# A change to a kernel

A Trainium2 kernel in raw Bass. Each change is traced through the code before it is run; then its result is given, and at the end why.

## The inputs

From the reference program:

~~~python
kernel_name = 'mk_adaln_ffn_d1_seqx_r8_42eab4'
~~~

The reference program's inputs, by name, type and shape:

~~~text
x: float32 [64, 32, 512]
cond_128: float32 [64, 128]
L0_cond_W0: float32 [128, 128]
L0_cond_b0: float32 [128]
L0_cond_W1: float32 [128, 128]
L0_cond_b1: float32 [128]
L0_cond_W2: float32 [128, 8]
L0_cond_b2: float32 [8]
L0_cond_weight: float32 [8, 32, 32, 1]
L0_cond_bias_k: float32 [8, 32]
L0_ffn_gate_w: float32 [512, 8]
L0_ffn_up_w: float32 [512, 1024]
L0_ffn_down_w: float32 [1024, 512]
L0_ffn_fc1_w: float32 [512, 256]
L0_ffn_fc2_w: float32 [256, 512]
L0_ffn_expert_w: float32 [256, 256]
L0_ffn_ln_gamma: float32 [512]
L0_ffn_ln_beta: float32 [512]
~~~

## The kernel

This version passes the check below. Parts that the changes do not touch are left out, as marked.

~~~python
import concourse.bass as bass
from concourse import mybir
from contextlib import ExitStack
def adaln_ffn_kernel(
    nc: bass.Bass,
    x: bass.AP,
    mlp: bass.AP,
    kernels: bass.AP,
    latents: bass.AP,
    experts: bass.AP,
    up_w: bass.AP,
    down_w: bass.AP,
    affine: bass.AP,
    out: bass.AP,
):
    fp32 = mybir.dt.float32
    f32r = mybir.dt.float32r
    ALU = mybir.AluOpType
    ACT = mybir.ActivationFunctionType
    AX = mybir.AxisListType
    NB, C, HID = x.shape
    K = kernels.shape[0]
    D = mlp.shape[0]
    INT = up_w.shape[1]
    LAT = experts.shape[0]
    NE = latents.shape[1] - LAT
    P = 128
    G = P // C
    NT = NB // G
    TB = 4
    TOK = TB * P
    NBLK = NT // TB
    HC, IC, LC = HID // P, INT // P, LAT // P
    EPS = 1e-5
    GC = 96
    WB = 4
    UPC = INT // 4
    DNC = IC // 4
    UP_BANK = [m % WB for m in range(IC)]
    LAT_BANK = [0, 1]
    GATE_BANK = 2
    MIX_BANK = [3, 0, 2, 3]
    MIX0_BANK = [6, 7, 4, 6]
    TOP_BANK = 1
    x_v = x.rearrange("(n g) c h -> (g c) n h", g=G)
    out_v = out.rearrange("(n g) c h -> (g c) n h", g=G)
    up_v = up_w.rearrange("(k p) n -> p k n", p=P)
    down_v = down_w.rearrange("(k p) n -> p k n", p=P)
    latents_v = latents.rearrange("(k p) n -> p k n", p=P)
    experts_v = experts.rearrange("(k p) n -> p k n", p=P)
    aggb_dram = nc.dram_tensor("aggb_dram", (NB * C,), fp32).ap()
    ctx = ExitStack()
    with ctx:
        def sb(name, shape, dt=fp32):
            return ctx.enter_context(nc.sbuf_tensor(name, shape, dt))
        def sem(name):
            return ctx.enter_context(nc.semaphore(name))
# ... lines 58 to 68 left out
        sq_hi = sb("sq_hi", [P, IC, TOK], f32r)
        sq_lo = sb("sq_lo", [P, IC, TOK], f32r)
# ... lines 71 to 74 left out
        relu_sq = sb("relu_sq", [P, 2, TOK])
        y_buf = sb("y_buf", [P, 2, HID])
# ... lines 77 to 97 left out
        expert_T = experts_sb[:, :, 0:LAT]
        fc2_raw = experts_sb[:, :, LAT:LAT + HID]
        mlp_sb = sb("mlp_sb", [D, mlp.shape[1]])
        cond_T = mlp_sb[:, 0:NB]
        w0_sb = mlp_sb[:, NB:NB + D]
        w1_sb = mlp_sb[:, NB + D:NB + 2 * D]
        w2_sb = mlp_sb[:, NB + 2 * D:NB + 2 * D + K]
        b0_sb = mlp_sb[:, NB + 2 * D + K:NB + 2 * D + K + 1]
        b1_sb = mlp_sb[:, NB + 2 * D + K + 1:NB + 2 * D + K + 2]
        kernels_sb = sb("kernels_sb", [K, kernels.shape[1]])
        weight_sb = kernels_sb[:, 0:C * C]
        bias_sb = kernels_sb[:, C * C:C * C + C]
        b2_sb = kernels_sb[0:1, C * C + C:C * C + C + K]
        hid1 = sb("hid1", [D, NB])
        hid2 = sb("hid2", [D, NB])
        att = sb("att", [NB, K])
        att_T = sb("att_T", [K, NB])
        neg_max = sb("neg_max", [NB, 1])
        exp_sum = sb("exp_sum", [NB, 1])
        exp_inv = sb("exp_inv", [NB, 1])
        att_bias = y_buf[0:K, 0, 0:TOK]
        aggb_rows = sb("aggb_rows", [NB, C])
        gate_sb = experts_sb[0:2 * NE, 0, 0:TOK]
        ident = sb("ident", [P, P])
        pick = sb("pick", [2 * NE, NE])
        ones = sb("ones", [K, P])
        half = sb("half", [P, 1])
        warm = sb("warm", [P, 1])
        ps = ctx.enter_context(nc.psum_tensor("ps", [P, 8, TOK], fp32))
        H1 = ps[:, 4, 64:64 + NB]
        H2 = ps[:, 4, 128:128 + NB]
        LOGIT = ps[0:NB, 4, 192:192 + K]
        ATT_T = ps[0:K, 4, 256:256 + NB]
        IDLE = ps[0:GC, 0, 0:2 * GC]
        AGG_B = ps[:, 1, :]
        AGGB_ROWS = ps[0:NB, 3, 0:C]
        Q = [ps[:, 6, :], ps[:, 7, :]]
        AGG = ps[:, 5, :].rearrange("p (c b) -> p c b", b=NB)
        def agg_src(q, g, tiles):
            return AGG[q * C:(q + 1) * C, :, g:tiles * G:G]
        def agg_part(g, q):
            return agg[g * C:(g + 1) * C, :, q:C:G].rearrange("i n c -> i c n")
        def mix_part(g, q):
            return mix[g * C:(g + 1) * C, :, g * C + q:(g + 1) * C:G].rearrange("i t c -> i c t")
        def shared(t):
            return ps[:, 4 + t % 2, :]
        def routed(t):
            return ps[:, 6 + t % 2, :]
        def last_shared(half):
            return [shared(TB - 1), ps[:, LAT_BANK[0], :]][half][:, 0:HID // 2]
        mlp_loaded = sem("mlp_loaded")
        kernels_loaded = sem("kernels_loaded")
# ... lines 150 to 156 left out
        zeroed = sem("zeroed")
        const_ready = sem("const_ready")
        dve_const = sem("dve_const")
        warmed = sem("warmed")
        h1_done = sem("h1_done")
        gelu_done = sem("gelu_done")
        h2_done = sem("h2_done")
        logit_done = sem("logit_done")
        max_done = sem("max_done")
        exp_done = sem("exp_done")
        inv_done = sem("inv_done")
        att_done = sem("att_done")
        attT_done = sem("attT_done")
        attT_copied = sem("attT_copied")
        agg_done = sem("agg_done")
        q_done = sem("q_done")
        q_hi_ready = sem("q_hi_ready")
        q_lo_ready = sem("q_lo_ready")
        attb_ready = sem("attb_ready")
        aggb_done = sem("aggb_done")
        aggb_copied = sem("aggb_copied")
        rows_done = sem("rows_done")
        rows_copied = sem("rows_copied")
        rows_stored = sem("rows_stored")
# ... lines 181 to 195 left out
        h_ready = sem("h_ready")
# ... lines 197 to 221 left out
        def wait_past(eng, semaphore, value):
            if not (isinstance(value, int) and value == 0):
                eng.wait_ge(semaphore, value)
        block = ctx.enter_context(nc.Block())
        @block.sync
        def _(sp):
            sp.dma_start(mlp_sb[:, :], mlp).then_inc(mlp_loaded, 16)
            sp.dma_start(kernels_sb[:, :], kernels).then_inc(kernels_loaded, 16)
            sp.dma_start(experts_sb[:, :, :], experts_v).then_inc(experts_loaded, 16)
            sp.dma_start(x_cur[:, :, :], x_v[:, 0:TB, :]).then_inc(x_loaded, 16)
            for i in range(4):
                sp.dma_start(up_raw[:, :, i * UPC:(i + 1) * UPC],
                             up_v[:, :, i * UPC:(i + 1) * UPC]).then_inc(up_loaded[i], 16)
            sp.wait_ge(rows_copied, 1)
            sp.dma_start(aggb_dram.rearrange("(b o) -> b o", o=C), aggb_rows[:, :]).then_inc(rows_stored, 16)
            sp.dma_start(latents_sb[:, :, :], latents_v).then_inc(latents_loaded, 16)
            sp.dma_start(affine_sb[:, :, :], affine.partition_broadcast(P)).then_inc(affine_loaded, 16)
            sp.wait_ge(rows_stored, 16)
            sp.dma_start(agg_b[:, TOK:], aggb_dram[TOK:].partition_broadcast(P)).then_inc(aggb_loaded, 16)
            sp.wait_ge(up_hi_ready, 4)
            sp.wait_ge(up_lo_ready, IC)
            for i in range(4):
                sp.dma_start(down_raw[:, i * DNC:(i + 1) * DNC, :],
                             down_v[:, i * DNC:(i + 1) * DNC, :]).then_inc(down_loaded[i], 16)
            def load_next_x(b):
                sp.wait_ge(mix_done, HC * (b + 1))
                sp.wait_ge(xbeta_ready, b + 1)
                sp.dma_start(x_cur[:, :, :], x_v[:, bass.ds((b + 1) * TB, TB), :]).then_inc(x_loaded, 16)
            def store_block(b, tiles=TB):
                for t in range(tiles):
                    sp.wait_ge(final_done, TB * b + t + 1)
                    sp.dma_start(out_v[:, bass.ds(b * TB + t, 1), :],
                                 out_buf[:, t:t + 1, :]).then_inc(stored[t], 16)
            with sp.Fori(0, NBLK - 1) as b:
                load_next_x(b)
                store_block(b)
            store_block(NBLK - 1, TB - 1)
            for half in (0, 1):
                cols = slice(half * HID // 2, (half + 1) * HID // 2)
                sp.wait_ge(final_done, NT + half)
                sp.dma_start(out_v[:, NT - 1:NT, cols], out_buf[:, TB - 1:TB, cols]).then_inc(stored[TB - 1], 16)
            for t in range(TB - 1):
                sp.wait_ge(stored[t], 16 * NBLK)
            sp.wait_ge(stored[TB - 1], 16 * (NBLK + 1))
        @block.gpsimd
        def _(pool):
            nc.gpsimd.memset(ident[:, :], 0.0).then_inc(zeroed, 1)
            nc.gpsimd.memset(pick[:, :], 0.0).then_inc(zeroed, 1)
            pool.wait_ge(zeroed, 2)
            nc.gpsimd.affine_select(out=ident[:, :], in_=ident[:, :], compare_op=ALU.not_equal, fill=1.0,
                                    base=0, pattern=[[-1, P]], channel_multiplier=1).then_inc(const_ready, 1)
            nc.gpsimd.affine_select(out=pick[:, :], in_=pick[:, :], compare_op=ALU.not_equal, fill=1.0,
                                    base=0, pattern=[[-1, NE]], channel_multiplier=1).then_inc(zeroed, 1)
            pool.wait_ge(zeroed, 3)
            nc.gpsimd.affine_select(out=pick[:, :], in_=pick[:, :], compare_op=ALU.not_equal, fill=1.0,
                                    base=-NE, pattern=[[-1, NE]], channel_multiplier=1).then_inc(const_ready, 1)
            nc.gpsimd.memset(mix[:, :, :], 0.0).then_inc(const_ready, 1)
            nc.gpsimd.memset(half[:, :], -0.5).then_inc(const_ready, 1)
            pool.wait_ge(attT_copied, 1)
            nc.gpsimd.tensor_tensor(
                att_bias.rearrange("k (b o) -> k b o", o=C),
                att_T[:, 0:TOK // C].unsqueeze(2).to_broadcast([K, TOK // C, C]),
                bias_sb.unsqueeze(1).to_broadcast([K, TOK // C, C]), ALU.mult).then_inc(attb_ready, 1)
            pool.wait_ge(fc1_hi_ready, 1)
            nc.gpsimd.tensor_tensor(fc1_lo[:, :, :], fc1_raw, fc1_hi[:, :, :].bitcast(fp32),
                                    ALU.subtract).then_inc(fc1_lo_ready, 1)
            pool.wait_ge(gate_hi_ready, 1)
            nc.gpsimd.tensor_tensor(gate_hl[:, :, NE:2 * NE], gate_raw, gate_hl[:, :, 0:NE].bitcast(fp32),
                                    ALU.subtract).then_inc(gate_lo_ready, 1)
            pool.wait_ge(agg_act, 2 * G)
            pool.wait_ge(agg_dve, 2 * G)
            def next_mix(b):
                pool.wait_ge(mix_done, HC * (b + 1))
                pool.wait_ge(xbeta_ready, b + 1)
                for g in range(G):
                    if g > 0:
                        pool.wait_ge(mix_ready, G * b + g)
                    r = slice(g * C, (g + 1) * C)
                    nc.gpsimd.tensor_copy(mix[r, :, r], agg[r, bass.ds((b + 1) * TB, TB), :]).then_inc(mix_ready, 1)
            def x_plus_beta(b):
                pool.wait_ge(x_loaded, 16 * (b + 1))
                wait_past(pool, final_done, TB * b)
                nc.gpsimd.tensor_tensor(x_beta, x_cur[:, :, :],
                                        beta_b.unsqueeze(1).to_broadcast([P, TB, HID]),
                                        ALU.add).then_inc(xbeta_ready, 1)
            def inverse_deviations(b):
                for t in range(TB):
                    pool.wait_ge(mv_done, 2 * (TB * b + t + 1))
                    nc.gpsimd.tensor_tensor(rstd[:, :], mv[:, 1:2], half[:, :], ALU.pow).then_inc(rstd_done, 1)
            pool.wait_ge(affine_loaded, 16)
            pool.wait_ge(down_hi_ready, 2)
            pool.wait_ge(down_lo_ready, 2)
            def pool_block(b):
                x_plus_beta(b)
                next_mix(b)
                pool.wait_ge(mix_ready, G * (b + 1))
                inverse_deviations(b)
            pool_block(0)
            with pool.Fori(1, NBLK - 1) as b:
                pool_block(b)
            x_plus_beta(NBLK - 1)
            inverse_deviations(NBLK - 1)
        @block.scalar
        def _(act):
            act.wait_ge(dve_const, 1)
            nc.scalar.activation(warm[:, :], warm[:, :], ACT.Gelu).then_inc(warmed, 1)
            act.wait_ge(mlp_loaded, 16)
            act.wait_ge(h1_done, 1)
            nc.scalar.activation(hid1[:, :], H1, ACT.Gelu, bias=b0_sb).then_inc(gelu_done, 1)
            act.wait_ge(h2_done, 1)
            nc.scalar.activation(hid2[:, :], H2, ACT.Gelu, bias=b1_sb).then_inc(gelu_done, 1)
            act.wait_ge(warmed, 1)
            nc.scalar.activation(warm[:, :], warm[:, :], ACT.Exp).then_inc(warmed, 1)
            act.wait_ge(logit_done, 1)
            act.wait_ge(max_done, 1)
            nc.scalar.activation(att[:, :], LOGIT, ACT.Exp, bias=neg_max[:, :],
                                 accum_out=exp_sum[:, :]).then_inc(exp_done, 1)
            def split_up(i):
                cols = slice(i * UPC, (i + 1) * UPC)
                act.wait_ge(up_loaded[i], 16)
                nc.scalar.copy(up_hi[:, :, cols], up_raw[:, :, cols]).then_inc(up_hi_ready, 1)
            def q_high(lc):
                act.wait_ge(q_done, lc + 1)
                nc.scalar.copy(q_hi[:, lc, :], Q[lc]).then_inc(q_hi_ready, 1)
            def mix_high(b, chunks=range(HC)):
                for c in chunks:
                    act.wait_ge(h_ready, HC * b + c + 1)
                    nc.scalar.copy(h_hi[:, c, :], h_full[:, c % 2, :]).then_inc(h_hi_ready, 1)
            q_high(0)
            act.wait_ge(const_ready, 3)
            act.wait_ge(agg_done, 1)
            for q in (0, 1):
                for g in range(G):
                    nc.scalar.copy(mix_part(g, q), agg_src(q, g, TB)).then_inc(mix0_act, 1)
            act.wait_ge(aggb_done, 1)
            nc.scalar.copy(agg_b[:, 0:TOK], AGG_B).then_inc(aggb_copied, 1)
            split_up(0)
            act.wait_ge(rows_done, 1)
            nc.scalar.copy(aggb_rows[:, :], AGGB_ROWS).then_inc(rows_copied, 1)
            mix_high(0, [0])
            split_up(1)
# ... lines 363 to 365 left out
            for q in (0, 1):
                for g in range(G):
                    nc.scalar.copy(agg_part(g, q), agg_src(q, g, NT)).then_inc(agg_act, 1)
            act.wait_ge(latents_loaded, 16)
            nc.scalar.copy(fc1_hi[:, :, :], fc1_raw).then_inc(fc1_hi_ready, 1)
            act.wait_ge(dve_const, 2)
            nc.scalar.copy(gate_hl[:, :, 0:NE], gate_raw).then_inc(gate_hi_ready, 1)
            def relu_square(b, m):
                act.wait_ge(up_done, IC * b + m + 1)
                wait_past(act, sq_lo_ready, IC * b + max(m - 1, 0))
                nc.scalar.activation(relu_sq[:, m % 2, :], ps[:, UP_BANK[m], :], ACT.Relu).then_inc(relu_done, 1)
                act.wait_ge(relu_done, IC * b + m + 1)
                nc.scalar.activation(relu_sq[:, m % 2, :], relu_sq[:, m % 2, :], ACT.Square).then_inc(square_done, 1)
            def latent_gate(b):
                for lc in range(LC):
                    act.wait_ge(lat_done, LC * b + lc + 1)
                    nc.scalar.copy(lat_hi[:, lc, :], ps[:, LAT_BANK[lc], :]).then_inc(lat_hi_ready, 1)
                act.wait_ge(gate_done, b + 1)
                nc.scalar.copy(gate_sb, ps[0:2 * NE, GATE_BANK, :]).then_inc(gate_copied, 1)
            def scale_routed(b):
                act.wait_ge(top2_done, b + 1)
                for t in range(TB):
                    act.wait_ge(routed_done, TB * b + t + 1)
                    wait_past(act, final_done, TB * b + max(t - 1, 0))
                    nc.scalar.mul(y_buf[:, t % 2, :], routed(t), top2[:, t:t + 1]).then_inc(scaled_done, 1)
            def down_high(i):
                ks = slice(i * DNC, (i + 1) * DNC)
                act.wait_ge(down_loaded[i], 16)
                nc.scalar.copy(down_hi[:, ks, :], down_raw[:, ks, :]).then_inc(down_hi_ready, 1)
            for m in range(IC):
                relu_square(0, m)
                if m == 1:
                    q_high(1)
                if m in (2, 3, 4, 5):
                    down_high(m - 2)
            latent_gate(0)
            mix_high(1)
            scale_routed(0)
            with act.Fori(1, NBLK - 1) as b:
                for m in range(IC):
                    relu_square(b, m)
                latent_gate(b)
                mix_high(b + 1)
                scale_routed(b)
            for m in range(IC):
                relu_square(NBLK - 1, m)
            latent_gate(NBLK - 1)
            scale_routed(NBLK - 1)
        @block.vector
        def _(dve):
            nc.vector.memset(warm[:, :], 0.0).then_inc(dve_const, 1)
            nc.vector.memset(gate_hl[:, :, :].bitcast(mybir.dt.uint32), 0).then_inc(dve_const, 1)
            nc.vector.memset(ones[:, :], 1.0).then_inc(dve_const, 1)
            dve.wait_ge(logit_done, 1)
            nc.vector.tensor_reduce(neg_max[:, :], LOGIT, AX.X, ALU.max, negate=True).then_inc(max_done, 1)
            dve.wait_ge(exp_done, 1)
            nc.vector.reciprocal(exp_inv[:, :], exp_sum[:, :]).then_inc(inv_done, 1)
            dve.wait_ge(inv_done, 1)
            nc.vector.tensor_scalar(att[:, :], att[:, :], exp_inv[:, :], None, ALU.mult).then_inc(att_done, 1)
            dve.wait_ge(attT_done, 1)
            nc.vector.tensor_copy(att_T[:, :], ATT_T).then_inc(attT_copied, 1)
            def split_up(m, n=1):
                cols = slice(m * P, (m + n) * P)
                dve.wait_ge(up_hi_ready, (m + n - 1) * P // UPC + 1)
                nc.vector.tensor_tensor(up_lo[:, :, cols], up_raw[:, :, cols],
                                        up_hi[:, :, cols].bitcast(fp32), ALU.subtract).then_inc(up_lo_ready, n)
            def q_low(lc):
                dve.wait_ge(q_hi_ready, lc + 1)
                nc.vector.tensor_tensor(q_lo[:, lc, :], Q[lc], q_hi[:, lc, :].bitcast(fp32),
                                        ALU.subtract).then_inc(q_lo_ready, 1)
            def mix_bias(b, c):
                dve.wait_ge(mix_done, HC * b + c + 1)
                bank = MIX0_BANK[c] if isinstance(b, int) and b == 0 else MIX_BANK[c]
                wait_past(dve, h_hi_ready, HC * b + max(c - 1, 0))
                wait_past(dve, h_lo_ready, HC * b + max(c - 1, 0))
                nc.vector.tensor_tensor(h_full[:, c % 2, :], ps[:, bank, :],
                                        agg_b[:, bass.ds(b * TOK, TOK)], ALU.add).then_inc(h_ready, 1)
            def mix_low(b, c):
                dve.wait_ge(h_hi_ready, HC * b + c + 1)
                nc.vector.tensor_tensor(h_lo[:, c, :], h_full[:, c % 2, :], h_hi[:, c, :].bitcast(fp32),
                                        ALU.subtract).then_inc(h_lo_ready, 1)
            q_low(0)
            dve.wait_ge(const_ready, 3)
            dve.wait_ge(agg_done, 1)
            for q in (2, 3):
                for g in range(G):
                    nc.vector.tensor_copy(mix_part(g, q), agg_src(q, g, TB)).then_inc(mix0_dve, 1)
            dve.wait_ge(aggb_copied, 1)
            mix_bias(0, 0)
            split_up(0)
            mix_low(0, 0)
# ... lines 457 to 469 left out
            def split_square(b, m):
                dve.wait_ge(square_done, IC * b + m + 1)
                nc.vector.tensor_copy(sq_hi[:, m, :], relu_sq[:, m % 2, :]).then_inc(sq_hi_ready, 1)
                dve.wait_ge(sq_hi_ready, IC * b + m + 1)
                nc.vector.tensor_tensor(sq_lo[:, m, :], relu_sq[:, m % 2, :], sq_hi[:, m, :].bitcast(fp32),
                                        ALU.subtract).then_inc(sq_lo_ready, 1)
            def latent_low(b):
                for lc in range(LC):
                    dve.wait_ge(lat_hi_ready, LC * b + lc + 1)
                    nc.vector.tensor_tensor(lat_lo[:, lc, :], ps[:, LAT_BANK[lc], :],
                                            lat_hi[:, lc, :].bitcast(fp32), ALU.subtract).then_inc(lat_lo_ready, 1)
            def top_two(b):
                dve.wait_ge(gate_lo_ready, 1)
                dve.wait_ge(logits_done, b + 1)
                for t in range(TB):
                    nc.vector.max(out=top8[:, t, :], in_=ps[:, TOP_BANK, t * NE:(t + 1) * NE]).then_inc(top8_done, 1)
                dve.wait_ge(top8_done, TB * (b + 1))
                nc.vector.tensor_tensor(top2[:, :], top8[:, :, 0], top8[:, :, 1], ALU.add).then_inc(top2_done, 1)
            def normalise(b, t):
# ... lines 489 to 498 left out
                dve.wait_ge(mv_done, 2 * n - 1)
                nc.vector.tensor_scalar(mv[:, 1:2], mv[:, 1:2], EPS, None, ALU.add).then_inc(mv_done, 1)
                nc.vector.scalar_tensor_tensor(out=y, in0=y, scalar=mv[:, 0:1], in1=gamma_b,
                                               op0=ALU.subtract, op1=ALU.mult).then_inc(gamma_done, 1)
                dve.wait_ge(gamma_done, n)
                dve.wait_ge(rstd_done, n)
# ... lines 505 to 509 left out
            def normalise_last():
# ... lines 511 to 522 left out
                dve.wait_ge(mv_done, 2 * n - 1)
                nc.vector.tensor_scalar(mv[:, 1:2], mv[:, 1:2], EPS, None, ALU.add).then_inc(mv_done, 1)
                nc.vector.scalar_tensor_tensor(out=y, in0=y, scalar=mv[:, 0:1], in1=gamma_b,
                                               op0=ALU.subtract, op1=ALU.mult).then_inc(gamma_done, 1)
                dve.wait_ge(gamma_done, n)
                dve.wait_ge(rstd_done, n)
                dve.wait_ge(xbeta_ready, b + 1)
                dve.wait_ge(stored[t], 16 * b)
                for cols in halves:
                    nc.vector.scalar_tensor_tensor(out=out_buf[:, t, cols], in0=y[:, cols], scalar=rstd[:, :],
                                                   in1=x_beta[:, t, cols], op0=ALU.mult,
                                                   op1=ALU.add).then_inc(final_done, 1)
            def down_low(i):
                ks = slice(i * DNC, (i + 1) * DNC)
                dve.wait_ge(down_hi_ready, i + 1)
                nc.vector.tensor_tensor(down_lo[:, ks, :], down_raw[:, ks, :], down_hi[:, ks, :].bitcast(fp32),
                                        ALU.subtract).then_inc(down_lo_ready, 1)
            for m in range(IC):
                split_square(0, m)
                if m == 1:
                    q_low(1)
                if m in (2, 3, 4, 5):
                    down_low(m - 2)
            latent_low(0)
            dve.wait_ge(aggb_loaded, 16)
            mix_bias(1, 0)
            mix_bias(1, 1)
            top_two(0)
            mix_low(1, 0)
            mix_bias(1, 2)
# ... lines 553 to 581 left out
        def _(pe):
            def stay_warm(n):
                for i in range(n):
                    nc.tensor.matmul(IDLE, gate_hl[:, 0, :], gate_hl[:, 1:3, :], start=True, stop=True)
            def fold_expert(lc, half, m):
                cols = slice(half * HID // 2, (half + 1) * HID // 2)
                return nc.tensor.matmul(Q[lc][:, cols], expert_T[:, m, lc * P:(lc + 1) * P],
                                        fc2_raw[:, m, cols], start=(m == 0), stop=(m == LC - 1))
            pe.wait_ge(dve_const, 3)
            stay_warm(11)
            pe.wait_ge(mlp_loaded, 16)
            nc.tensor.matmul(H1, w0_sb, cond_T, start=True, stop=True).then_inc(h1_done, 1)
            stay_warm(5)
            pe.wait_ge(gelu_done, 1)
            nc.tensor.matmul(H2, w1_sb, hid1[:, :], start=True, stop=True).then_inc(h2_done, 1)
            stay_warm(4)
            pe.wait_ge(kernels_loaded, 16)
            pe.wait_ge(gelu_done, 2)
            nc.tensor.matmul(LOGIT, hid2[:, :], w2_sb, start=True, stop=False)
            nc.tensor.matmul(LOGIT, ones[0:1, 0:NB], b2_sb, start=False, stop=True).then_inc(logit_done, 1)
            pe.wait_ge(experts_loaded, 16)
            fold_expert(0, 0, 0)
            fold_expert(0, 0, 1)
            fold_expert(0, 1, 0)
            pe.wait_ge(const_ready, 1)
            pe.wait_ge(att_done, 1)
            nc.tensor.transpose(ATT_T, att[:, :], ident[0:NB, 0:NB]).then_inc(attT_done, 1)
            fold_expert(0, 1, 1).then_inc(q_done, 1)
            pe.wait_ge(attT_copied, 1)
            for c in range(C // G):
                last = nc.tensor.matmul(AGG[:, c, :], weight_sb[:, c * P:(c + 1) * P], att_T[:, :],
                                        start=True, stop=True)
            last.then_inc(agg_done, 1)
            nc.tensor.matmul(AGGB_ROWS, att_T[:, :], bias_sb, start=True, stop=True).then_inc(rows_done, 1)
            pe.wait_ge(attb_ready, 1)
            nc.tensor.matmul(AGG_B, ones[:, :], att_bias, start=True, stop=True).then_inc(aggb_done, 1)
            def mix_chunk(b, c, bank):
                for t in range(TB):
                    last = nc.tensor.matmul(ps[:, bank, t * P:(t + 1) * P],
                                            x_cur[:, t, c * P:(c + 1) * P], mix[:, t, :], start=True, stop=True)
                last.then_inc(mix_done, 1)
            pe.wait_ge(q_lo_ready, 1)
            pe.wait_ge(x_loaded, 16)
            pe.wait_ge(mix0_act, 2 * G)
            pe.wait_ge(mix0_dve, 2 * G)
            mix_chunk(0, 0, MIX0_BANK[0])
            mix_chunk(0, 1, MIX0_BANK[1])
            mix_chunk(0, 2, MIX0_BANK[2])
            pe.wait_ge(h_ready, 1)
            mix_chunk(0, 3, MIX0_BANK[3])
            def three_products(dst, a_hi, a_lo, b_hi, b_lo, first, last):
                nc.tensor.matmul(dst, a_hi, b_hi, start=first, stop=False)
                nc.tensor.matmul(dst, a_hi, b_lo, start=False, stop=False)
                return nc.tensor.matmul(dst, a_lo, b_hi, start=False, stop=last)
            def up_chunk(m, c):
                cols = slice(m * P, (m + 1) * P)
                return three_products(ps[:, UP_BANK[m], :], up_hi[:, c, cols], up_lo[:, c, cols],
                                      h_hi[:, c, :], h_lo[:, c, :], c == 0, c == HC - 1)
            def up_first_block():
                for c in range(HC):
                    pe.wait_ge(h_hi_ready, c + 1)
                    pe.wait_ge(h_lo_ready, c + 1)
                    for m in range(WB):
                        if c == 0:
                            pe.wait_ge(up_lo_ready, m + 1)
                        if c == 0 and m == 3:
                            pe.wait_ge(rows_copied, 1)
                        last = up_chunk(m, c)
                        if c == HC - 1:
                            last.then_inc(up_done, 1)
                for half in (0, 1):
                    for m in range(LC):
                        last = fold_expert(1, half, m)
                last.then_inc(q_done, 1)
                for m in range(WB, IC):
                    pe.wait_ge(up_lo_ready, m + 1)
                    pe.wait_ge(relu_done, m - WB + 1)
                    for c in range(HC):
                        last = up_chunk(m, c)
                    last.then_inc(up_done, 1)
            def up_product(b):
                for m in range(IC):
                    if m == 1:
                        pe.wait_ge(top2_done, b)
                    if m >= WB:
                        pe.wait_ge(relu_done, IC * b + m - WB + 1)
                    for c in range(HC):
                        if m == 0:
                            pe.wait_ge(h_hi_ready, HC * b + c + 1)
                            pe.wait_ge(h_lo_ready, HC * b + c + 1)
                        last = up_chunk(m, c)
                    last.then_inc(up_done, 1)
            def latent_product(b):
                for lc in range(LC):
                    cols = slice(lc * P, (lc + 1) * P)
                    pe.wait_ge(relu_done, IC * b + WB + lc + 1)
                    for c in range(HC):
                        last = three_products(ps[:, LAT_BANK[lc], :], fc1_hi[:, c, cols], fc1_lo[:, c, cols],
                                              h_hi[:, c, :], h_lo[:, c, :], c == 0, c == HC - 1)
                    last.then_inc(lat_done, 1)
            def gate_product(b):
                pe.wait_ge(relu_done, IC * b + WB + LC + 1)
                for c in range(HC):
                    nc.tensor.matmul(ps[0:GC, GATE_BANK, :], gate_hl[:, c, :], h_hi[:, c, :],
                                     start=(c == 0), stop=False)
                    last = nc.tensor.matmul(ps[0:GC, GATE_BANK, :], gate_hl[:, c, :], h_lo[:, c, :],
                                            start=False, stop=(c == HC - 1))
                last.then_inc(gate_done, 1)
            def logits_to_rows(b):
                pe.wait_ge(lat_lo_ready, LC * b + 2)
                pe.wait_ge(gate_copied, b + 1)
                for t in range(TB):
                    last = nc.tensor.matmul(ps[:, TOP_BANK, t * NE:(t + 1) * NE],
                                            gate_sb[:, t * P:(t + 1) * P], pick[:, :],
                                            start=True, stop=True)
                last.then_inc(logits_done, 1)
            def down_product(b, first_block=False, last_block=False):
                for t in range(TB):
                    rows = slice(t * P, (t + 1) * P)
                    wait_past(pe, y_done, TB * b + max(t - 1, 0))
                    for lc in range(LC):
# ... lines 703 to 705 left out
                        last = three_products(routed(t), lat_hi[:, lc, rows], lat_lo[:, lc, rows],
                                              q_hi[:, lc, :], q_lo[:, lc, :], lc == 0, lc == LC - 1)
                    last.then_inc(routed_done, 1)
                    if last_block and t == 0:
                        logits_to_rows(b)
# ... lines 711 to 713 left out
                    if last_block and t == TB - 1:
                        for half in (0, 1):
                            cols = slice(half * HID // 2, (half + 1) * HID // 2)
                            for m in range(IC):
                                last = three_products(last_shared(half), sq_hi[:, m, rows], sq_lo[:, m, rows],
                                                      down_hi[:, m, cols], down_lo[:, m, cols],
                                                      m == 0, m == IC - 1)
                            last.then_inc(shared_done, 1)
                        continue
                    for m in range(IC):
# ... lines 724 to 727 left out
                        last = three_products(shared(t), sq_hi[:, m, rows], sq_lo[:, m, rows],
                                              down_hi[:, m, :], down_lo[:, m, :], m == 0, m == IC - 1)
                    last.then_inc(shared_done, 1)
            def block_of(b, first_block=False, last_block=False):
                if first_block:
                    up_first_block()
# ... lines 734 to 740 left out
                if not last_block:
# ... lines 742 to 748 left out
                    mix_chunk(b + 1, 2, MIX_BANK[2])
                    pe.wait_ge(h_ready, HC * (b + 1) + 1)
                    mix_chunk(b + 1, 3, MIX_BANK[3])
                down_product(b, first_block, last_block)
# ... lines 753 to 756 left out
_OUTS = [((64, 32, 512), 'float32')]
def kernel(x, cond_128, L0_cond_W0, L0_cond_b0, L0_cond_W1, L0_cond_b1, L0_cond_W2, L0_cond_b2, L0_cond_weight,
           L0_cond_bias_k, L0_ffn_gate_w, L0_ffn_up_w, L0_ffn_down_w, L0_ffn_fc1_w, L0_ffn_fc2_w,
           L0_ffn_expert_w, L0_ffn_ln_gamma, L0_ffn_ln_beta):
    import numpy as _np
    import concourse.bacc as _bacc
    from concourse import mybir as _mybir
    from concourse.bass_utils import run_bass_kernel_spmd as _run
    a = [_np.asarray(v) for v in (cond_128, L0_cond_W0, L0_cond_W1, L0_cond_W2, L0_cond_b0, L0_cond_b1)]
    cond, w0, w1, w2, b0, b1 = a
    weight, bias_k, b2 = (_np.asarray(v) for v in (L0_cond_weight, L0_cond_bias_k, L0_cond_b2))
    nk = bias_k.shape[0]
    b2_rows = _np.zeros((nk, nk), b2.dtype)
    b2_rows[0] = b2
    ins = {
        "x": x,
        "mlp": _np.concatenate([cond.T, w0, w1, w2, b0[:, None], b1[:, None]], axis=1),
        "kernels": _np.concatenate([weight.reshape(nk, -1), bias_k, b2_rows], axis=1),
        "latents": _np.concatenate([_np.asarray(L0_ffn_fc1_w), _np.asarray(L0_ffn_gate_w)], axis=1),
        "experts": _np.concatenate([_np.asarray(L0_ffn_expert_w).T, _np.asarray(L0_ffn_fc2_w)], axis=1),
        "up_w": L0_ffn_up_w,
        "down_w": L0_ffn_down_w,
        "affine": _np.stack([_np.asarray(L0_ffn_ln_gamma), _np.asarray(L0_ffn_ln_beta)]),
    }
    nc = _bacc.Bacc("TRN2", target_bir_lowering=False, num_devices=1)
    arrays, args = {}, []
    for name, value in ins.items():
        v = _np.ascontiguousarray(value)
        arrays[f"in_{name}_dram"] = v
        args.append(nc.dram_tensor(f"in_{name}_dram", v.shape, _mybir.dt.from_np(v.dtype), kind="ExternalInput").ap())
    for i, (shape, dtype) in enumerate(_OUTS):
        dt = _mybir.dt.from_np(_np.dtype(dtype))
        args.append(nc.dram_tensor(f"out_{i}_dram", shape, dt, kind="ExternalOutput").ap())
    adaln_ffn_kernel(nc, *args)
# ... lines 791 to 794 left out
~~~

## The check

Each version is built for the chip and then run in the instruction-level simulator with its race detector on. The run must end, and the outputs must be finite and agree with the reference within bounds. A version can fail by a data race, a semaphore race, a deadlock, NaN or inf, wrong values, a read of memory that it has not written, or a refusal by the build. The simulator fills memory that was never written with NaN and refuses most reads of bytes that still belong to an earlier tile.

## Change 1, to the kernel above

~~~diff
--- before.py
+++ after.py
@@ -19,8 +19,9 @@
     ACT = mybir.ActivationFunctionType
     AX = mybir.AxisListType
     NB, C, HID = x.shape
-    K = kernels.shape[0]
     D = mlp.shape[0]
+    K = mlp.shape[1] - NB - 2 * D - 2
+    GR = kernels.shape[0] // 3
     INT = up_w.shape[1]
     LAT = experts.shape[0]
     NE = latents.shape[1] - LAT
@@ -32,6 +33,7 @@
     NBLK = NT // TB
     HC, IC, LC = HID // P, INT // P, LAT // P
     EPS = 1e-5
+    ONE_BITS = 0x3F800000
     GC = 96
     WB = 4
     UPC = INT // 4
@@ -40,7 +42,7 @@
     LAT_BANK = [0, 1]
     GATE_BANK = 2
     MIX_BANK = [3, 0, 2, 3]
-    MIX0_BANK = [6, 7, 4, 6]
+    MIX0_BANK = [7, 4, 7, 4]
     TOP_BANK = 1
     x_v = x.rearrange("(n g) c h -> (g c) n h", g=G)
     out_v = out.rearrange("(n g) c h -> (g c) n h", g=G)
@@ -104,30 +106,34 @@
         w2_sb = mlp_sb[:, NB + 2 * D:NB + 2 * D + K]
         b0_sb = mlp_sb[:, NB + 2 * D + K:NB + 2 * D + K + 1]
         b1_sb = mlp_sb[:, NB + 2 * D + K + 1:NB + 2 * D + K + 2]
-        kernels_sb = sb("kernels_sb", [K, kernels.shape[1]])
-        weight_sb = kernels_sb[:, 0:C * C]
-        bias_sb = kernels_sb[:, C * C:C * C + C]
+        kernels_sb = sb("kernels_sb", [3 * GR, kernels.shape[1]])
+        weight_raw = kernels_sb[:, 0:C * C]
+        bias_raw = kernels_sb[:, C * C:C * C + C]
         b2_sb = kernels_sb[0:1, C * C + C:C * C + C + K]
         hid1 = sb("hid1", [D, NB])
         hid2 = sb("hid2", [D, NB])
-        att = sb("att", [NB, K])
-        att_T = sb("att_T", [K, NB])
+        att_exp = sb("att_exp", [NB, K])
+        att = relu_sq[0:NB, 0, 0:3 * GR].rearrange("b (g k) -> b g k", g=3)
+        att_T = relu_sq[0:2 * GR, 1, 0:NB]
+        att_parts = sq_hi[0:3 * GR, C * C // TOK, 0:NB]
+        weight_parts = sq_hi[0:3 * GR, 0:C * C // TOK, :].rearrange("k a n -> k (a n)")
+        bias_parts = sq_lo[0:2 * GR, 0, :]
         neg_max = sb("neg_max", [NB, 1])
         exp_sum = sb("exp_sum", [NB, 1])
         exp_inv = sb("exp_inv", [NB, 1])
-        att_bias = y_buf[0:K, 0, 0:TOK]
+        att_bias = y_buf[0:2 * GR, 0, 0:TOK]
         aggb_rows = sb("aggb_rows", [NB, C])
         gate_sb = experts_sb[0:2 * NE, 0, 0:TOK]
         ident = sb("ident", [P, P])
         pick = sb("pick", [2 * NE, NE])
-        ones = sb("ones", [K, P])
+        ones = sq_lo[0:2 * GR, 1, 0:P]
         half = sb("half", [P, 1])
         warm = sb("warm", [P, 1])
         ps = ctx.enter_context(nc.psum_tensor("ps", [P, 8, TOK], fp32))
         H1 = ps[:, 4, 64:64 + NB]
         H2 = ps[:, 4, 128:128 + NB]
         LOGIT = ps[0:NB, 4, 192:192 + K]
-        ATT_T = ps[0:K, 4, 256:256 + NB]
+        ATT_T = ps[0:3 * GR, 4, 256:256 + NB]
         IDLE = ps[0:GC, 0, 0:2 * GC]
         AGG_B = ps[:, 1, :]
         AGGB_ROWS = ps[0:NB, 3, 0:C]
@@ -168,6 +174,12 @@
         att_done = sem("att_done")
         attT_done = sem("attT_done")
         attT_copied = sem("attT_copied")
+        att_hi_ready = sem("att_hi_ready")
+        att_lo_ready = sem("att_lo_ready")
+        weight_hi_ready = sem("weight_hi_ready")
+        weight_lo_ready = sem("weight_lo_ready")
+        attb_hi_ready = sem("attb_hi_ready")
+        attb_lo_ready = sem("attb_lo_ready")
         agg_done = sem("agg_done")
         q_done = sem("q_done")
         q_hi_ready = sem("q_hi_ready")
@@ -277,11 +289,9 @@
                                     base=-NE, pattern=[[-1, NE]], channel_multiplier=1).then_inc(const_ready, 1)
             nc.gpsimd.memset(mix[:, :, :], 0.0).then_inc(const_ready, 1)
             nc.gpsimd.memset(half[:, :], -0.5).then_inc(const_ready, 1)
-            pool.wait_ge(attT_copied, 1)
-            nc.gpsimd.tensor_tensor(
-                att_bias.rearrange("k (b o) -> k b o", o=C),
-                att_T[:, 0:TOK // C].unsqueeze(2).to_broadcast([K, TOK // C, C]),
-                bias_sb.unsqueeze(1).to_broadcast([K, TOK // C, C]), ALU.mult).then_inc(attb_ready, 1)
+            pool.wait_ge(attb_hi_ready, 1)
+            nc.gpsimd.tensor_tensor(bias_parts[GR:2 * GR, :], att_bias[GR:2 * GR, :],
+                                    bias_parts[GR:2 * GR, :].bitcast(fp32), ALU.subtract).then_inc(attb_lo_ready, 1)
             pool.wait_ge(fc1_hi_ready, 1)
             nc.gpsimd.tensor_tensor(fc1_lo[:, :, :], fc1_raw, fc1_hi[:, :, :].bitcast(fp32),
                                     ALU.subtract).then_inc(fc1_lo_ready, 1)
@@ -334,7 +344,7 @@
             nc.scalar.activation(warm[:, :], warm[:, :], ACT.Exp).then_inc(warmed, 1)
             act.wait_ge(logit_done, 1)
             act.wait_ge(max_done, 1)
-            nc.scalar.activation(att[:, :], LOGIT, ACT.Exp, bias=neg_max[:, :],
+            nc.scalar.activation(att_exp[:, :], LOGIT, ACT.Exp, bias=neg_max[:, :],
                                  accum_out=exp_sum[:, :]).then_inc(exp_done, 1)
             def split_up(i):
                 cols = slice(i * UPC, (i + 1) * UPC)
@@ -347,7 +357,10 @@
                 for c in chunks:
                     act.wait_ge(h_ready, HC * b + c + 1)
                     nc.scalar.copy(h_hi[:, c, :], h_full[:, c % 2, :]).then_inc(h_hi_ready, 1)
-            q_high(0)
+            act.wait_ge(attT_done, 1)
+            nc.scalar.copy(att_parts[:, :], ATT_T).then_inc(att_hi_ready, 1)
+            act.wait_ge(attb_ready, 1)
+            nc.scalar.copy(bias_parts, att_bias).then_inc(attb_hi_ready, 1)
             act.wait_ge(const_ready, 3)
             act.wait_ge(agg_done, 1)
             for q in (0, 1):
@@ -394,8 +407,8 @@
                 nc.scalar.copy(down_hi[:, ks, :], down_raw[:, ks, :]).then_inc(down_hi_ready, 1)
             for m in range(IC):
                 relu_square(0, m)
-                if m == 1:
-                    q_high(1)
+                if m in (0, 1):
+                    q_high(m)
                 if m in (2, 3, 4, 5):
                     down_high(m - 2)
             latent_gate(0)
@@ -415,15 +428,34 @@
         def _(dve):
             nc.vector.memset(warm[:, :], 0.0).then_inc(dve_const, 1)
             nc.vector.memset(gate_hl[:, :, :].bitcast(mybir.dt.uint32), 0).then_inc(dve_const, 1)
-            nc.vector.memset(ones[:, :], 1.0).then_inc(dve_const, 1)
+            nc.vector.memset(ones[:, :].bitcast(mybir.dt.uint32), ONE_BITS).then_inc(dve_const, 1)
+            nc.vector.memset(att[:, :, :], 0.0).then_inc(dve_const, 1)
+            dve.wait_ge(kernels_loaded, 16)
+            nc.vector.tensor_copy(weight_parts, weight_raw).then_inc(weight_hi_ready, 1)
+            dve.wait_ge(weight_hi_ready, 1)
+            lo = slice(2 * GR, 3 * GR)
+            nc.vector.tensor_tensor(weight_parts[lo, :], weight_raw[lo, :], weight_parts[lo, :].bitcast(fp32),
+                                    ALU.subtract).then_inc(weight_lo_ready, 1)
             dve.wait_ge(logit_done, 1)
             nc.vector.tensor_reduce(neg_max[:, :], LOGIT, AX.X, ALU.max, negate=True).then_inc(max_done, 1)
             dve.wait_ge(exp_done, 1)
             nc.vector.reciprocal(exp_inv[:, :], exp_sum[:, :]).then_inc(inv_done, 1)
             dve.wait_ge(inv_done, 1)
-            nc.vector.tensor_scalar(att[:, :], att[:, :], exp_inv[:, :], None, ALU.mult).then_inc(att_done, 1)
+            dve.wait_ge(dve_const, 4)
+            nc.vector.tensor_scalar(att[:, :, 0:K], att_exp[:, :].unsqueeze(1).to_broadcast([NB, 3, K]),
+                                    exp_inv[:, :], None, ALU.mult).then_inc(att_done, 1)
             dve.wait_ge(attT_done, 1)
-            nc.vector.tensor_copy(att_T[:, :], ATT_T).then_inc(attT_copied, 1)
+            nc.vector.tensor_copy(att_T[:, :], ATT_T[0:2 * GR, :]).then_inc(attT_copied, 1)
+            dve.wait_ge(att_hi_ready, 1)
+            lo = slice(GR, 2 * GR)
+            nc.vector.tensor_tensor(att_parts[lo, :], ATT_T[lo, :], att_parts[lo, :].bitcast(fp32),
+                                    ALU.subtract).then_inc(att_lo_ready, 1)
+            dve.wait_ge(attT_copied, 1)
+            nc.vector.tensor_tensor(
+                att_bias.rearrange("k (b o) -> k b o", o=C),
+                att_T[:, 0:TOK // C].unsqueeze(2).to_broadcast([2 * GR, TOK // C, C]),
+                bias_raw[0:2 * GR, :].unsqueeze(1).to_broadcast([2 * GR, TOK // C, C]),
+                ALU.mult).then_inc(attb_ready, 1)
             def split_up(m, n=1):
                 cols = slice(m * P, (m + n) * P)
                 dve.wait_ge(up_hi_ready, (m + n - 1) * P // UPC + 1)
@@ -444,7 +476,6 @@
                 dve.wait_ge(h_hi_ready, HC * b + c + 1)
                 nc.vector.tensor_tensor(h_lo[:, c, :], h_full[:, c % 2, :], h_hi[:, c, :].bitcast(fp32),
                                         ALU.subtract).then_inc(h_lo_ready, 1)
-            q_low(0)
             dve.wait_ge(const_ready, 3)
             dve.wait_ge(agg_done, 1)
             for q in (2, 3):
@@ -539,8 +570,8 @@
                                         ALU.subtract).then_inc(down_lo_ready, 1)
             for m in range(IC):
                 split_square(0, m)
-                if m == 1:
-                    q_low(1)
+                if m in (0, 1):
+                    q_low(m)
                 if m in (2, 3, 4, 5):
                     down_low(m - 2)
             latent_low(0)
@@ -598,37 +629,39 @@
             pe.wait_ge(kernels_loaded, 16)
             pe.wait_ge(gelu_done, 2)
             nc.tensor.matmul(LOGIT, hid2[:, :], w2_sb, start=True, stop=False)
-            nc.tensor.matmul(LOGIT, ones[0:1, 0:NB], b2_sb, start=False, stop=True).then_inc(logit_done, 1)
+            nc.tensor.matmul(LOGIT, ones[0:1, 0:NB].bitcast(fp32), b2_sb, start=False, stop=True).then_inc(logit_done, 1)
+            stay_warm(1)
             pe.wait_ge(experts_loaded, 16)
             fold_expert(0, 0, 0)
-            fold_expert(0, 0, 1)
-            fold_expert(0, 1, 0)
+            stay_warm(1)
             pe.wait_ge(const_ready, 1)
             pe.wait_ge(att_done, 1)
-            nc.tensor.transpose(ATT_T, att[:, :], ident[0:NB, 0:NB]).then_inc(attT_done, 1)
-            fold_expert(0, 1, 1).then_inc(q_done, 1)
-            pe.wait_ge(attT_copied, 1)
+            nc.tensor.transpose(ATT_T, att[:, :, :].rearrange("b g k -> b (g k)"), ident[0:NB, 0:NB]).then_inc(attT_done, 1)
+            stay_warm(3)
+            pe.wait_ge(weight_lo_ready, 1)
+            pe.wait_ge(att_lo_ready, 1)
             for c in range(C // G):
-                last = nc.tensor.matmul(AGG[:, c, :], weight_sb[:, c * P:(c + 1) * P], att_T[:, :],
+                last = nc.tensor.matmul(AGG[:, c, :], weight_parts[:, c * P:(c + 1) * P], att_parts[:, :],
                                         start=True, stop=True)
             last.then_inc(agg_done, 1)
-            nc.tensor.matmul(AGGB_ROWS, att_T[:, :], bias_sb, start=True, stop=True).then_inc(rows_done, 1)
-            pe.wait_ge(attb_ready, 1)
-            nc.tensor.matmul(AGG_B, ones[:, :], att_bias, start=True, stop=True).then_inc(aggb_done, 1)
+            pe.wait_ge(attT_copied, 1)
+            nc.tensor.matmul(AGGB_ROWS, att_T[0:K, :], bias_raw[0:K, :], start=True, stop=True).then_inc(rows_done, 1)
+            fold_expert(0, 0, 1)
+            pe.wait_ge(attb_lo_ready, 1)
+            nc.tensor.matmul(AGG_B, ones[:, :], bias_parts, start=True, stop=True).then_inc(aggb_done, 1)
             def mix_chunk(b, c, bank):
                 for t in range(TB):
                     last = nc.tensor.matmul(ps[:, bank, t * P:(t + 1) * P],
                                             x_cur[:, t, c * P:(c + 1) * P], mix[:, t, :], start=True, stop=True)
                 last.then_inc(mix_done, 1)
-            pe.wait_ge(q_lo_ready, 1)
             pe.wait_ge(x_loaded, 16)
             pe.wait_ge(mix0_act, 2 * G)
             pe.wait_ge(mix0_dve, 2 * G)
             mix_chunk(0, 0, MIX0_BANK[0])
             mix_chunk(0, 1, MIX0_BANK[1])
+            pe.wait_ge(h_ready, 1)
             mix_chunk(0, 2, MIX0_BANK[2])
-            pe.wait_ge(h_ready, 1)
-            mix_chunk(0, 3, MIX0_BANK[3])
+            fold_expert(0, 1, 0)
             def three_products(dst, a_hi, a_lo, b_hi, b_lo, first, last):
                 nc.tensor.matmul(dst, a_hi, b_hi, start=first, stop=False)
                 nc.tensor.matmul(dst, a_hi, b_lo, start=False, stop=False)
@@ -649,6 +682,11 @@
                         last = up_chunk(m, c)
                         if c == HC - 1:
                             last.then_inc(up_done, 1)
+                    if c == 0:
+                        pe.wait_ge(h_ready, 2)
+                        mix_chunk(0, 3, MIX0_BANK[3])
+                        fold_expert(0, 1, 1).then_inc(q_done, 1)
+                pe.wait_ge(h_ready, 3)
                 for half in (0, 1):
                     for m in range(LC):
                         last = fold_expert(1, half, m)
@@ -768,10 +806,13 @@
     nk = bias_k.shape[0]
     b2_rows = _np.zeros((nk, nk), b2.dtype)
     b2_rows[0] = b2
+    one = _np.concatenate([weight.reshape(nk, -1), bias_k, b2_rows], axis=1)
+    grouped = _np.zeros((3, 32, one.shape[1]), one.dtype)
+    grouped[:, :nk] = one
     ins = {
         "x": x,
         "mlp": _np.concatenate([cond.T, w0, w1, w2, b0[:, None], b1[:, None]], axis=1),
-        "kernels": _np.concatenate([weight.reshape(nk, -1), bias_k, b2_rows], axis=1),
+        "kernels": grouped.reshape(3 * 32, -1),
         "latents": _np.concatenate([_np.asarray(L0_ffn_fc1_w), _np.asarray(L0_ffn_gate_w)], axis=1),
         "experts": _np.concatenate([_np.asarray(L0_ffn_expert_w).T, _np.asarray(L0_ffn_fc2_w)], axis=1),
         "up_w": L0_ffn_up_w,
~~~

### Trace

1. The hunks, in order.
 - Shapes: `K` now comes from `mlp.shape[1]`; `GR = kernels.shape[0] // 3`; `ONE_BITS` is new.
 - `MIX0_BANK` goes from [6,7,4,6] to [7,4,7,4].
 - `kernels_sb` has 3*GR rows. `att`, `att_T`, `att_parts`, `weight_parts`, `bias_parts` and `ones` become views of `relu_sq`, `sq_hi` and `sq_lo`; `att_exp` is new; `ATT_T` has 3*GR partitions.
 - Six new semaphores.
 - Pool: the bias product is replaced by the low half of `bias_parts`.
 - ACT: Exp writes `att_exp`; `q_high(0)` is replaced by copies to `att_parts` and `bias_parts`; `q_high` moves to m in (0, 1).
 - DVE: `ones` set by bits, `att` zeroed, weight split, three-copy scaling, `att_T` copy, att low part, bias product; `q_low` moves to m in (0, 1).
 - PE: more `stay_warm`, split products, rearranged `fold_expert` and `mix_chunk`.
 - Host: `kernels` is padded to three groups of 32 rows.

2. Shapes. `mlp` has NB + D + D + K + 2 columns, so K is recovered. `kernels` has 96 rows, so GR = 32. With NB = 64, C = 32, HID = 512: G = 4, NT = 16, TOK = 512, HC = 4, NBLK = 4. C*C = 1024, so `weight_parts` is `sq_hi[0:96, 0:2, :]` viewed as 96 x 1024, and `att_parts` is slot 2, columns 0:64. They do not overlap. `bias_parts` is `sq_lo` slot 0 and `ones` slot 1. `b2_sb` is row 0 of group 0, where the host puts b2. The bases are defined before the views.

3. Is the sum right? `att` rows hold three zero-padded copies of 32, so the transpose gives three groups. Group 0 is att_hi * w_hi. Group 1 is att_lo * w_hi, from `att_parts[lo, :]` at 32:64. Group 2 is att_hi * w_lo, from `weight_parts[lo, :]` at 64:96. That is the three-product form. For `AGG_B`, rows 0:32 are the rounded bias product and rows 32:64 its remainder, summed by ones. The padding is written: `memset(att[:, :, :], 0.0)` and the zero rows of `grouped`. 0x3F800000 is 127 * 2^23, exact in fp32, so the memset gives 1.0. Values hold.

4. Operands. Each DVE subtraction with two SBUF inputs starts both in one quadrant (`weight_raw[lo]` and `weight_parts[lo]` at 64). The att subtraction has one PSUM input and one SBUF input. Pool reads only SBUF. In-place outputs use the same pattern as their input. Legal.

5. Do the aliases collide with later owners? `relu_square(0, 0)` writes `relu_sq` after `up_done` 1. PE has by then issued the transpose and `AGGB_ROWS`, and its matmuls complete in program order; DVE's read of `att_T` reaches ACT through `attb_ready`. `split_square` writes `sq_hi` and `sq_lo` after `square_done`, which follows `up_done`, later than the AGG and AGG_B matmuls. `att_bias` in `y_buf` is read by Pool before `attb_lo_ready`, which PE waits on. Ordered.

6. Banks for block 0's mixing. Chunk 0 writes bank 7, chunk 1 bank 4. Bank 4's earlier readers are closed by `pe.wait_ge(att_lo_ready, 1)` and `pe.wait_ge(attT_copied, 1)`. Chunk 2 reuses bank 7 after `h_ready` 1; chunk 3 reuses bank 4 after `h_ready` 2; `fold_expert(1, ...)` takes bank 7 after `h_ready` 3. All three waits match the reader they need. Q[0] in bank 6 opens its second half with start only after the first half has both its products.

7. Deadlock? PE's c == 0 pass needs `up_lo_ready` 4 and `rows_copied`. The four m chunks cover 512 columns; ACT's printed `split_up(0)`, `mix_high(0, [0])` and `split_up(1)` feed them, if UPC is 256 as eight chunks would give. `mix_bias(0, 1)` needs `mix_done` 2, already issued. The DVE lines 457 to 469 and ACT lines 363 to 365 are left out, so their order against chunk 3 is not settled here. `q_done` 1 is raised in the c == 0 pass, before `up_done` 1, so `q_high(0)` after `relu_square(0, 0)` is served.

8. The start-up chain: DVE raises `attT_copied` and waits `att_hi_ready`; ACT raises `att_hi_ready` after only `attT_done`. DVE then raises `att_lo_ready` and `attb_ready`; ACT copies `bias_parts`; Pool raises `attb_lo_ready`. No cycle. `dve_const` rises in queue order; PE's 3 covers `ones`, and 4 covers the zeroed `att`.

9. PSUM access inside that chain. ACT: `act.wait_ge(attT_done, 1)`, then `nc.scalar.copy(att_parts[:, :], ATT_T)`, reading bank 4, partitions 0:96. DVE: `dve.wait_ge(attT_done, 1)`, then `nc.vector.tensor_copy(att_T[:, :], ATT_T[0:2 * GR, :])`, reading bank 4, partitions 0:64. Does anything order the two? DVE's `dve.wait_ge(att_hi_ready, 1)` comes after its copy. ACT waits for no `attT_copied`. ACT's previous work is Exp, whose `exp_done` precedes `att_done` and so the transpose; DVE's previous work is the scaling that raised `att_done`. Both engines are therefore idle and released by the same increment.

10. Is a read against a read harmless? The Trainium skill's PSUM page says that ScalarE and VectorE must not access one bank and quadrant at once, reads against reads included, and that it raises `PSUM_COLLISION`. Here quadrants 0 and 1 of bank 4 are shared, with even the same columns 256:320. The neighbouring reads of AGG are different: ACT takes q 0, 1 and DVE q 2, 3, so they fall in different quadrants. LOGIT's two readers are chained by `max_done`, and Q's by `q_hi_ready`. Only the new pair has no order.

11. Remaining PSUM pairs: DVE's `ATT_T[lo, :]` read follows `att_hi_ready`; PE's warm matmuls write bank 0; `AGGB_ROWS` is bank 3, AGG_B bank 1, and bank 1's next writer follows `h_ready`, itself after `aggb_copied`. Clean.

12. Weighing. Values, operand rules and aliases hold. The fault found is the unordered ACT and DVE access to bank 4, quadrants 0 and 1, released by the same increment. The forecast is a data race of the PSUM bank kind; the doubt left is whether the detector counts two reads.

Verdict before the run: it fails with a data race (chance of passing: 36 in 100).

### Result

The version failed with a data race.

~~~text
PsumBankConflict: PSUM bank conflict (core 0): Activation READ(ps) and the earlier DVE READ(ps) both use PSUM bank 4, partitions 0-31, and nothing orders them: the earlier instruction is DVE instruction #10 and engine Activation is only synchronized with DVE instructions through #9.
Prior Instruction I-605 : DVE TensorCopy wait:S[attT_done]>=1 out=[dt.float32@relu_sq_set+512:[[1024, 64], [1, 64]]] in=[dt.float32@ps_set+2304:[[4096, 64], [1, 64]]]  update:S[attT_copied]++1
Current Instruction I-288 : ACT TensorCopy wait:S[attT_done]>=1 out=[dt.float32r@sq_hi_set+1024:[[4096, 96], [1, 64]]] in=[dt.float32@ps_set+2304:[[4096, 96], [1, 64]]]  update:S[att_hi_ready]++1
~~~

## Why change 1 failed

Another version passed the same check. Against the failing version:

~~~diff
--- before.py
+++ after.py
@@ -289,9 +289,11 @@
                                     base=-NE, pattern=[[-1, NE]], channel_multiplier=1).then_inc(const_ready, 1)
             nc.gpsimd.memset(mix[:, :, :], 0.0).then_inc(const_ready, 1)
             nc.gpsimd.memset(half[:, :], -0.5).then_inc(const_ready, 1)
+            pool.wait_ge(const_ready, 4)
             pool.wait_ge(attb_hi_ready, 1)
             nc.gpsimd.tensor_tensor(bias_parts[GR:2 * GR, :], att_bias[GR:2 * GR, :],
                                     bias_parts[GR:2 * GR, :].bitcast(fp32), ALU.subtract).then_inc(attb_lo_ready, 1)
+            pool.wait_ge(attb_lo_ready, 1)
             pool.wait_ge(fc1_hi_ready, 1)
             nc.gpsimd.tensor_tensor(fc1_lo[:, :, :], fc1_raw, fc1_hi[:, :, :].bitcast(fp32),
                                     ALU.subtract).then_inc(fc1_lo_ready, 1)
@@ -357,8 +359,6 @@
                 for c in chunks:
                     act.wait_ge(h_ready, HC * b + c + 1)
                     nc.scalar.copy(h_hi[:, c, :], h_full[:, c % 2, :]).then_inc(h_hi_ready, 1)
-            act.wait_ge(attT_done, 1)
-            nc.scalar.copy(att_parts[:, :], ATT_T).then_inc(att_hi_ready, 1)
             act.wait_ge(attb_ready, 1)
             nc.scalar.copy(bias_parts, att_bias).then_inc(attb_hi_ready, 1)
             act.wait_ge(const_ready, 3)
@@ -445,11 +445,12 @@
             nc.vector.tensor_scalar(att[:, :, 0:K], att_exp[:, :].unsqueeze(1).to_broadcast([NB, 3, K]),
                                     exp_inv[:, :], None, ALU.mult).then_inc(att_done, 1)
             dve.wait_ge(attT_done, 1)
-            nc.vector.tensor_copy(att_T[:, :], ATT_T[0:2 * GR, :]).then_inc(attT_copied, 1)
+            nc.vector.tensor_copy(att_parts[:, :], ATT_T).then_inc(att_hi_ready, 1)
             dve.wait_ge(att_hi_ready, 1)
             lo = slice(GR, 2 * GR)
             nc.vector.tensor_tensor(att_parts[lo, :], ATT_T[lo, :], att_parts[lo, :].bitcast(fp32),
                                     ALU.subtract).then_inc(att_lo_ready, 1)
+            nc.vector.tensor_copy(att_T[:, :], ATT_T[0:2 * GR, :]).then_inc(attT_copied, 1)
             dve.wait_ge(attT_copied, 1)
             nc.vector.tensor_tensor(
                 att_bias.rearrange("k (b o) -> k b o", o=C),
~~~

After the transpose raises `attT_done`, two engines read its result. ACT waits `act.wait_ge(attT_done, 1)` and runs `nc.scalar.copy(att_parts[:, :], ATT_T)` (I-288). DVE waits for the same increment and runs `nc.vector.tensor_copy(att_T[:, :], ATT_T[0:2 * GR, :])` (I-605). Both read bank 4, columns 256:320; ACT covers partitions 0:96 and DVE 0:64, so quadrants 0 and 1 are shared. DVE's `dve.wait_ge(att_hi_ready, 1)` stands after its copy, and ACT never waits for `attT_copied` there, so ACT is synchronized with DVE only through #9 while the copy is #10.

In the kernel before the change only DVE read `ATT_T`, through the single `tensor_copy`.

The repair deletes ACT's wait and copy and lets DVE write `att_parts` itself, then do the subtraction and the `att_T` copy. All three readers of `ATT_T` are then on one engine. That is a cure: the second reading engine is gone. The same diff also adds two Pool waits, `pool.wait_ge(const_ready, 4)` and `pool.wait_ge(attb_lo_ready, 1)`, before and after the Pool subtraction on partitions 32:64. That subtraction does not read `ATT_T`, so these waits are no part of this cure, and the message does not speak of them.

The deciding rule comes from the Trainium skill's PSUM page and matches the message: two engines must not access one bank and quadrant at once, reads included. The page measured ScalarE-read with VectorE-read raising `PSUM_COLLISION` and mostly returning wrong data, so a chip would be harmed when the reads overlap. This kernel on a chip is not run.

The trace in hindsight. The forecast was right. Steps 9 and 10 decided it: step 9 found both engines released by one `attT_done` increment with no order between them, and step 10 applied the read-against-read rule. The message names that very pair. No step weighs the order of Pool's subtraction on partitions 32:64 against its neighbours in the Pool queue, where the repair adds its two waits. The result settles step 12's doubt, "whether the detector counts two reads": it does. Step 7 left lines 363 to 365 and 457 to 469 open and took eight up chunks as a condition; the printed row of 4096 elements for `sq_hi` gives IC = 8, so that condition holds. The claims about values in step 3 were not run in the failing version.

To carry over. When a change gives a PSUM result a second reader on another engine, check that some wait orders the two reads whenever they share a bank and quadrant. A common wait on the producer orders neither reader against the other.
